# A change to a kernel

A Trainium2 kernel in raw Bass. Each change is traced through the code before it is run; then its result is given, and at the end why.

## The inputs

From the reference program:

~~~python
kernel_name = 'mk_decoder_postln_d2_seqx_r8_03e50f'
~~~

The reference program's inputs, by name, type and shape:

~~~text
x: float32 [128, 64, 128]
ctx_1024: float32 [128, 64, 128]
mask_Bx1xS2_if1: int32 [128, 1, 64]
L0_attn_Wq: float32 [128, 128]
L0_attn_Wk: float32 [128, 128]
L0_attn_Wv: float32 [256, 128]
L0_attn_Wg: float32 [256, 128]
L0_attn_Wgk1: float32 [32, 128]
L0_attn_Wgk2: float32 [128, 32]
L0_attn_bgk2: float32 [128]
L0_attn_Wout: float32 [128, 256]
L0_attn_rms_w: float32 [64]
L0_xattn_Wq: float32 [128, 128]
L0_xattn_bq: float32 [128]
L0_xattn_Wk: float32 [128, 128]
L0_xattn_bk: float32 [128]
L0_xattn_Wo: float32 [128, 128]
L0_xattn_bo: float32 [128]
L0_ffn_w_gate: float32 [512, 128]
L0_ffn_w_up: float32 [512, 128]
L0_ffn_w_down: float32 [128, 512]
L1_attn_W_attn: float32 [128, 384]
L1_attn_b_attn: float32 [384]
L1_attn_W_proj: float32 [128, 128]
L1_attn_b_proj: float32 [128]
L1_attn_temperature: float32 [1]
L1_xattn_Wq: float32 [128, 128]
L1_xattn_Wk: float32 [128, 128]
L1_xattn_Wv: float32 [128, 128]
L1_xattn_Wo: float32 [128, 128]
L1_ffn_base_w: float32 [128, 128]
L1_ffn_base_b: float32 [128]
L1_ffn_lora_A: float32 [128, 8]
L1_ffn_lora_B: float32 [8, 8, 128]
L1_ffn_router_w: float32 [8, 128]
L1_ffn_router_b: float32 [8]
~~~

## The kernel

This version passes the check below. Parts that the changes do not touch are left out, as marked.

~~~python
from contextlib import ExitStack
import numpy as np
import concourse.bass as bass
from concourse import mybir
SUBLAYERS = 6
NSEQ, SEQ, D = 128, 64, 128
P = 128
TILE = 2 * SEQ
NT = NSEQ * SEQ // TILE
G = 4
NG = NT // G
GW = G * TILE
# ... lines 13 to 20 left out
INNER = 512
E, R = 8, 8
LN_EPS = 1e-5
ROUND = float(1.5 * 2 ** 23)
HALF_OFFSET = 1536.0
ROUND_HALF = ROUND + 0x6400 + 512
# ... lines 27 to 33 left out
X = mybir.AxisListType.X
# ... lines 35 to 84 left out
def back(g, p, t, k, groups=NG):
    over, t = (t - k) // G, (t - k) % G
    g, p = g + over, (p + over) % 2
    if not 0 <= g < groups:
        return None
    return g, p, t
class Part:
    def __init__(self, early=None, halves=(), lag=0, parts=2 * G, groups=NG, body=None, drain=None, prepare=None):
        self.early, self.halves, self.lag, self.parts = early, halves, lag, parts
        self.groups, self.body, self.drain, self.prepare = groups, body, drain, prepare or (lambda stage, g: None)
    def ahead(self, t):
        for n in range(t * self.parts // G, (t + 1) * self.parts // G):
            self.early(0, 0, n)
    def slot(self, n):
        for half in self.halves:
            half(n // G, n // G % 2, n % G)
# ... lines 101 to 108 left out
        before = slotted[i - 1] if i else None
        after = slotted[i + 1] if i + 1 < len(slotted) else mix
# ... lines 111 to 127 left out
    before = slotted[-1]
# ... lines 129 to 132 left out
class Counts:
# ... lines 134 to 136 left out
        self.last, self.base, self.adopted = {}, {}, {}
# ... lines 138 to 145 left out
    def freed(self, eng, *banks):
        for name in sorted({self.last[n][0] for n in banks}):
            self.wait(eng, name, max(self.last[n][1] for n in banks if self.last[n][0] == name))
    def __getitem__(self, name):
        return self.adopted[name] if name in self.adopted else self.sems[name]
    def await_tile(self, eng, name, g, t):
        self.wait(eng, name, g * G + (t + 1))
    def await_nth(self, eng, name, g, n, per):
        self.wait(eng, name, g * per + n)
# ... lines 155 to 157 left out
    def free_group(self, eng, name, g, per, turn=2):
        if not (isinstance(g, int) and g < turn):
            self.wait(eng, name, (g - turn) * per + per)
    def free_last(self, eng, name, g, t, k):
        if isinstance(g, int) and g * G + t < k:
            return
        self.wait(eng, name, g * G + (t + 1 - k))
# ... lines 165 to 181 left out
    b.stats = sb("stats", [P, 2, G, 6], F32)
    b.dm, b.sm, b.sv, b.dm2, b.v1, b.v2, b.vv, b.shift = (
        sb(n, [P, G], F32) for n in ("dm", "sm", "sv", "dm2", "v1", "v2", "vv", "shift"))
# ... lines 185 to 189 left out
    c.await_tile(eng, "out_done", g, t)
# ... lines 191 to 202 left out
    c.await_tile(eng, "stats", g, G - 1)
# ... lines 204 to 221 left out
def scalar_normalise(nc, eng, sh, b, c, g, p, t):
    c.await_nth(eng, "rstd", g, NORM_OPS, NORM_OPS)
    nc.scalar.activation(tokens(sh, g, t, 1), b.h[:, p, t, :], ACT.Identity,
                         bias=b.nshift[:, p, t:t + 1], scale=b.rstd[:, p, t:t + 1]).then_inc(c["norm"], 1)
# ... lines 226 to 240 left out
def vector_softmax_in(nc, eng, c, S, mx, pe_in, g, t):
    pp = t % 2
# ... lines 243 to 249 left out
def start_at(nc, ctx, name, base):
    if base > nc.sbuf_base:
        ctx.enter_context(nc.sbuf_tensor(f"{name}_below", [P, (base - nc.sbuf_base) // 4], F32))
def attention_over_keys(nc, sh, ac, am, prev):
    with ExitStack() as ctx:
        b = Shared()
        def sb(name, shape, dt=F32):
            return ctx.enter_context(nc.sbuf_tensor(f"keys_{name}", shape, dt))
        def kept(name, shape, dt=F32):
            return sh.ctx.enter_context(nc.sbuf_tensor(f"keys_{name}", shape, dt, side="right"))
        def bank(name, n=1):
            return ctx.enter_context(nc.psum_tensor(f"keys_{name}", [P, n * 512], F32))
# ... lines 262 to 292 left out
        OB = [bank("O0"), bank("O1")]
# ... lines 294 to 308 left out
        c.last = {**{n: ("sub", 2 * NT) for n in range(4)}, 4: ("v", 4 * NG), 5: ("pT", 4 * NT),
                  6: ("h", 2 * NT), 7: ("h", 2 * NT)}
        stage.normed = lambda eng, g: eng.wait_ge(c["norm"], (g + 1) * G)
        @stage.on("sync")
        def _(sp):
# ... lines 314 to 326 left out
        def _(pool):
            def prepare(stage_, g):
                if stage_ == 2 and 4 <= g < 4 + 2 * G:
                    nc.gpsimd.memset(vz[:, (g - 4) // G, (g - 4) % G, :, :, :], 0.0).then_inc(c["zeros"], 1)
            def early(g, p, part):
# ... lines 332 to 344 left out
            def slot(g, p, t):
# ... lines 346 to 349 left out
        def _(pe):
            def prepare(stage_, g):
# ... lines 352 to 380 left out
            def early(g, p, part):
# ... lines 382 to 447 left out
            def turn(g, p, t, half):
                if g == 0 and t == 0 and half == 0:
                    prev.c.freed(pe, 5)
                if half == 0:
                    c.await_tile(pe, "exp", g, t)
                    c.free_last(pe, "pT", 2 * g, 2 * t, 1)
                else:
                    c.await_nth(pe, "pT", 2 * g, 2 * t + 1, G)
                for j in range(4):
                    last = nc.tensor.transpose(T[:, j * P:(j + 1) * P],
                                               pexp[:, t % 2, (4 * half + j) * P:(4 * half + j + 1) * P],
                                               sh.ident[:, :])
                last.then_inc(c["pT_done"], 1)
            def output(g, p, t):
                c.await_tile(pe, "oT", g, t)
                nc.tensor.matmul(OB[t % 2][:, 2 * P:2 * P + D], oT[:, t % 2, :], wo[0 if g < NG else 1][:, :], start=True, stop=True) \
                    .then_inc(c["out_done"], 1)
# ... lines 465 to 478 left out
        def _(act):
# ... lines 480 to 488 left out
            def early(g, p, part):
# ... lines 490 to 520 left out
            def second(g, p, t):
# ... lines 522 to 525 left out
                if n := back(g, p, t, 0, 2 * NG):
                    gg, _, tt = n
                    if gg == 0 and tt == 0:
                        nc.scalar.preload_act_table_set("exp_and_others")
                    c.await_tile(act, "sub", gg, tt)
# ... lines 531 to 534 left out
        def _(dve):
            def prepare(stage_, g):
                if stage_ == 0 and g == -1:
# ... lines 538 to 543 left out
                    nc.vector.reciprocal(qscale[0][:, :], temp[:, :]).then_inc(c["prep"], 1)
                if stage_ == 0 and g == 0:
                    dve.wait_ge(c["bo"], 1)
                    nc.vector.tensor_tensor(bo[:, :], bo[:, :], OB[1][:, 2 * P:2 * P + D], ALU.add).then_inc(c["bo"], 1)
# ... lines 548 to 559 left out
            def weighted(g, p, t):
                o = OB[t % 2]
                c.await_tile(dve, "pv", g, t)
                c.free_last(dve, "oT", g, t, 2)
                nc.vector.reciprocal(rinv[:, t % 2, :], o[:, P:2 * P]).then_inc(c["rinv"], 1)
# ... lines 565 to 567 left out
            def slot(g, p, t):
# ... lines 569 to 572 left out
                if n := back(g, p, t, 3, 2 * NG):
                    gg, p2, tt = n
                    if tt == 0 and gg < NG:
                        c.await_nth(dve, "xr", gg, 1, 1)
# ... lines 577 to 579 left out
def attention_over_queries(nc, sh, a, prev):
    with ExitStack() as ctx:
        b = Shared()
        LEFT = 3
        def sb(name, shape, dt=F32):
            return ctx.enter_context(nc.sbuf_tensor(f"cross_{name}", shape, dt))
        def kept(name, shape, dt=F32):
            return sh.ctx.enter_context(nc.sbuf_tensor(f"cross_{name}", shape, dt, side="right"))
        def bank(name, n=1):
            return ctx.enter_context(nc.psum_tensor(f"cross_{name}", [P, n * 512], F32))
# ... lines 590 to 610 left out
        OB = bank("O", 2)
        OUT = bank("OUT")
# ... lines 613 to 624 left out
        c.last = {**{n: ("exp", NT) for n in range(4)}, 4: ("v", NG), 5: ("oT", NT), 6: ("oT", NT), 7: ("h", NT)}
        stage.normed = lambda eng, g: eng.wait_ge(c["norm"], (g + 1) * G)
        @stage.on("sync")
        def _(sp):
            for g in range(NG):
                c.free_group(sp, "k_done", g, 1)
                sp.dma_start(cT[:, g % 2, :], a["ctx_T"][:, bass.ds(g * GW, GW)]).then_inc(c[f"ctx{g % 2}"], 16)
        @stage.on("gpsimd")
        def _(pool):
            def early(g, p, part):
# ... lines 635 to 644 left out
            def add_bias(g):
                x = tokens(sh, g).rearrange("q (t d) -> q t d", d=D)
                c.await_nth(pool, "xT_done", g, 1, 1)
                nc.gpsimd.tensor_tensor(x, x, bo[:, :].unsqueeze(1).to_broadcast([P, G, D]), ALU.add) \
                    .then_inc(c["xr"], 1)
            def scale_values(g, p, t):
                pp = t % 2
                c.await_tile(pool, "rinv", g, t)
# ... lines 653 to 657 left out
                nc.gpsimd.tensor_tensor(
                    vz[:, pp, :, :].rearrange("q r (j c) -> q (r j) c", c=40)[:, :, 0:HD],
                    vtok[:, p, t, :].rearrange("q (h c) -> q h c", c=HD),
                    rinv[:, pp, :].unsqueeze(2).to_broadcast([P, H, HD]), ALU.mult).then_inc(c["vz"], 1)
            def halve(g, p, t):
# ... lines 663 to 666 left out
                if n := back(g, p, t, 1):
                    gg, _, tt = n
                    c.await_tile(pool, "exp", gg, tt)
                    c.free_last(pool, "sums", gg, tt, 2)
                    ev = pexp[:, tt, :].rearrange("q (r j k) -> q r j k", r=4, j=QH)[:, 0:LEFT, :, :]
                    nc.gpsimd.tensor_tensor(pairs[:, tt % 2, :, :, :], ev[:, :, :, 0:SEQ // 2], ev[:, :, :, SEQ // 2:],
                                            ALU.add).then_inc(c["paired"], 1)
# ... lines 674 to 682 left out
        def _(pe):
            def project(w, src, name):
                nc.tensor.matmul(E_[:, :], w[:, :], src, start=True, stop=True).then_inc(c[name], 1)
            def early(g, p, part):
# ... lines 687 to 700 left out
                if part == 3:
                    c.await_nth(pe, "qT", g, 1, 1)
                    pe.wait_ge(c[f"ctx{p}"], (g - p) * 8 + 16)
# ... lines 704 to 720 left out
            def weigh(g, p, t):
                if g == 0 and t == 0:
                    prev.c.freed(pe, 5, 6)
                c.await_tile(pe, "vz", g, t)
# ... lines 725 to 734 left out
            def output(g, p, t):
                if g == 0 and t == 0:
                    prev.c.freed(pe, 7)
                c.await_tile(pe, "oT", g, t)
                c.free_last(pe, "h", g, t, 1)
                nc.tensor.matmul(OUT[:, t * D:(t + 1) * D], oT[:, t % 2, :, :].rearrange("q s k -> q (s k)"), wo[:, :],
                                 start=True, stop=True).then_inc(c["out_done"], 1)
# ... lines 742 to 751 left out
        def _(act):
            def early(g, p, part):
# ... lines 754 to 764 left out
                if part == 3:
# ... lines 766 to 768 left out
                    nc.scalar.activation(kT[:, p, :], E_[:, :], ACT.Identity, bias=bk[:, 0:1]).then_inc(c["kT"], 1)
# ... lines 770 to 774 left out
            def first(g, p, t):
                if n := back(g, p, t, 3):
                    gg, _, tt = n
                    c.await_tile(act, "pv", gg, tt)
# ... lines 779 to 782 left out
            def second(g, p, t):
                if n := back(g, p, t, 0):
                    gg, _, tt = n
                    c.await_tile(act, "mx", gg, tt)
# ... lines 787 to 789 left out
                    for r in range(LEFT, 4):
                        for j in range(QH):
                            h = QH * r + j
                            last = nc.scalar.activation(pexp[:, tt, h * SEQ:(h + 1) * SEQ], quads(S)[:, r, j, :], ACT.Exp,
                                                        bias=least[:, tt % 2, h:h + 1], scale=-1.0,
                                                        accum_out=sums[:, tt % 2, h:h + 1])
                    last.then_inc(c["direct"], 1)
                    c.await_tile(act, "sub", gg, tt)
# ... lines 798 to 803 left out
        def _(dve):
            def prepare(stage_, g):
# ... lines 806 to 810 left out
            def invert_sums(g, p, t):
                pp = t % 2
                c.await_tile(dve, "paired", g, t)
                nc.vector.tensor_reduce(sums[:, pp, :].rearrange("q (r j) -> q r j", j=QH)[:, 0:LEFT, :],
                                        pairs[:, pp, :, :, :], X, ALU.add).then_inc(c["sums"], 1)
                c.await_tile(dve, "sums", g, t)
                c.await_tile(dve, "direct", g, t)
                c.free_last(dve, "vz", g, t, 2)
                nc.vector.reciprocal(rinv[:, pp, :], sums[:, pp, :]).then_inc(c["rinv"], 1)
            def slot(g, p, t):
                if n := back(g, p, t, 0):
                    gg, _, tt = n
                    pp = tt % 2
                    c.await_tile(dve, "scores", gg, tt)
                    c.free_last(dve, "direct", gg, tt, 2)
                    m = least[:, pp, :].rearrange("q (r j) -> q r j", j=QH)
                    nc.vector.tensor_reduce(m[:, LEFT:, :], quads(S)[:, LEFT:, :, :], X, ALU.min).then_inc(c["mx"], 1)
                    nc.vector.tensor_reduce(m[:, 0:LEFT, :], quads(S)[:, 0:LEFT, :, :], X, ALU.min).then_inc(c["my"], 1)
                    c.await_tile(dve, "my", gg, tt)
# ... lines 830 to 833 left out
                if n := back(g, p, t, 3):
                    gg, p2, tt = n
                    if tt == 0:
                        c.await_nth(dve, "xr", gg, 1, 1)
# ... lines 838 to 844 left out
def gated_linear_attention(nc, sh, a):
    with ExitStack() as ctx:
        b = Shared()
        def sb(name, shape, dt=F32):
            return ctx.enter_context(nc.sbuf_tensor(f"gla_{name}", shape, dt))
        def bank(name, n=1):
            return ctx.enter_context(nc.psum_tensor(f"gla_{name}", [P, n * 512], F32))
# ... lines 852 to 857 left out
        bias, ones = sb("bias", [3, G, D], BF16), sb("ones", [3, P], BF16)
# ... lines 859 to 882 left out
        b.stats, b.mv = sb("stats", [P, 2, G, 6]), sb("mv", [P, 2, G, 2])
# ... lines 884 to 889 left out
        OB, OUT = bank("OB"), bank("OUT")
# ... lines 891 to 926 left out
        c.last = {**{n: ("at", 2 * NG * AT) for n in range(GH)}, 4: ("ex", NG * G), 5: ("yT", 2 * NG),
                  6: ("yT", 2 * NG), 7: ("h", 2 * NG)}
        stage.normed = lambda eng, g: eng.wait_ge(c["norm"], (g + 1) * G)
        @stage.on("gpsimd")
        def _(pool):
# ... lines 932 to 968 left out
            def norm_scales(g, p):
                c.await_nth(pool, "moments", g, G, G)
# ... lines 971 to 1010 left out
            return Part(body=body, drain=drain)
        @stage.on("tensor")
        def _(pe):
# ... lines 1014 to 1086 left out
            def turn(g, i, bank_):
                await_pair(pe, "yg", g, i, 1, 1)
                for t in range(2):
                    for f in range(2):
                        last = nc.tensor.transpose(bank_[:, t * VW + f * P:t * VW + (f + 1) * P],
                                                   yg[:, i, t, f * P:(f + 1) * P], sh.ident[:, :])
                last.then_inc(c["yT_done"], 1)
            def output(g, i):
# ... lines 1095 to 1100 left out
                last.then_inc(c["out_done"], 1)
# ... lines 1102 to 1176 left out
            return Part(body=body, drain=drain)
        @stage.on("scalar")
        def _(act):
# ... lines 1180 to 1187 left out
            def softplus(g):
# ... lines 1189 to 1194 left out
                nc.scalar.activation(zl[:, :], ze[:, :], ACT.Ln, bias=1.0).then_inc(c["zl"], 1)
# ... lines 1196 to 1242 left out
            def turned(g, i, bank_):
                await_pair(act, "yT_done", g, i, 1, 1)
                free_pair(act, "out_done", g, i, 1, 1)
                nc.scalar.activation(yT[:, i, :, :], bank_[:, :].rearrange("q (t n) -> q t n", n=VW), ACT.Copy) \
                    .then_inc(c["yT"], 1)
            def normalise(g, p, t):
                c.await_nth(act, "rstd", g, 4, 4)
                nc.scalar.activation(tokens(sh, g, t, 1), b.h[:, p, t, :], ACT.Identity,
                                     bias=b.nshift[:, p, t:t + 1], scale=b.rstd[:, p, t:t + 1]).then_inc(c["norm"], 1)
# ... lines 1252 to 1312 left out
            return Part(body=body, drain=drain)
        @stage.on("vector")
        def _(dve):
# ... lines 1316 to 1328 left out
            nc.vector.tensor_scalar(part[:, :], cut0[:, :], sh.ident[0:3, 0:1], None, ALU.mult).then_inc(c["split"], 1)
# ... lines 1330 to 1336 left out
            nc.vector.tensor_copy(bias[:, :, :], b3[:, :].unsqueeze(1).to_broadcast([3, G, D])).then_inc(c["split"], 1)
# ... lines 1338 to 1375 left out
            def sum_squares(g, p, i):
                await_pair(dve, "sq", g, i, 1, 1)
                nc.vector.tensor_reduce(ss[:, p, i * 2 * GH:(i + 1) * 2 * GH],
                                        sq[:, i, :, :].rearrange("q t (h e) -> q (t h) e", h=GH), X, ALU.add) \
                    .then_inc(c["ss"], 1)
            def mean_square(g, p):
                c.await_nth(dve, "ss", g, 2, 2)
                c.free_group(dve, "r", g, R, turn=1)
                nc.vector.tensor_scalar(sse[:, :], ss[:, p, :], 1.0 / GDV, LN_EPS, ALU.mult, ALU.add).then_inc(c["r"], 1)
            def refine_roots(g):
# ... lines 1386 to 1390 left out
                nc.vector.tensor_scalar(r3[:, :], r2[:, :], -0.5, 1.5, ALU.mult, ALU.add).then_inc(c["r"], 1)
                c.await_nth(dve, "r", g, 4, R)
                c.free_group(dve, "y", g, 2, turn=1)
# ... lines 1394 to 1402 left out
            def residual(g, p, i):
                if i == 0:
                    c.free_group(dve, "norm", g, G)
                await_pair(dve, "out_done", g, i, 1, 1)
                nc.vector.tensor_tensor(b.h[:, p, 2 * i:2 * i + 2, :], OUT[:, 0:2 * D].rearrange("q (t d) -> q t d", d=D),
                                        tokens(sh, g, 2 * i, 2).rearrange("q (t d) -> q t d", d=D), ALU.add) \
                    .then_inc(c["h"], 1)
                await_pair(dve, "h", g, i, 1, 1)
                for t in (2 * i, 2 * i + 1):
                    nc.vector.bn_stats(b.stats[:, p, t, :], b.h[:, p, t, :]).then_inc(c["stats"], 1)
            def moments(g, p):
                c.await_nth(dve, "stats", g, G, G)
                c.free_group(dve, "rstd", g, 4)
                for t in range(G):
                    nc.vector.bn_aggr(b.mv[:, p, t, :], b.stats[:, p, t, :]).then_inc(c["moments"], 1)
            def body(g, p, ahead):
# ... lines 1419 to 1424 left out
                if k:
                    residual(g - 2, p, 0)
                if m:
                    place(g, p, 0)
                if k:
                    residual(g - 2, p, 1)
                    moments(g - 2, p)
# ... lines 1432 to 1442 left out
            def drain(n):
                if n == 0:
                    residual(NG - 2, 0, 0)
                    sum_squares(NG - 1, 1, 1)
                    mean_square(NG - 1, 1)
                    residual(NG - 2, 0, 1)
                    moments(NG - 2, 0)
# ... lines 1450 to 1452 left out
                if n == 2:
                    residual(NG - 1, 1, 0)
                    residual(NG - 1, 1, 1)
                    moments(NG - 1, 1)
            return Part(body=body, drain=drain)
        return stage
def quantised_ffn(nc, sh, a, prev):
    with ExitStack() as ctx:
        b = Shared()
        def sb(name, shape, dt=F32):
            return ctx.enter_context(nc.sbuf_tensor(f"ffn_{name}", shape, dt))
        def kept(name, shape, dt=F32):
            return sh.ctx.enter_context(nc.sbuf_tensor(f"ffn_{name}", shape, dt, side="right"))
        def bank(name, dt=F32):
            return ctx.enter_context(nc.psum_tensor(f"ffn_{name}", [P, 512 if dt == F32 else 1024], dt))
        start_at(nc, ctx, "ffn", sh.early_end)
        b.h = sb("h", [P, 2, G, D])
        b.stats = sb("stats", [P, 2, G, 6])
        b.mv = sb("mv", [P, 2, G, 2])
        b.ve, b.rstd, b.shift, b.nshift = (sb(n, [P, 2, G]) for n in ("ve", "rstd", "shift", "nshift"))
        NCH = INNER // P
        wi = [kept(f"wi{i}", [P, INNER], BF16) for i in range(3)]
        wabs, wmean, wscale = kept("wabs", [P, 3]), kept("wmean", [P, 3]), kept("wscale", [P, 3])
        up_down, floor_up = kept("up_down", [P, 1]), kept("floor_up", [P, 1])
        ones = kept("ones", [P, P])
        ident = kept("ident", [P, P], F16)
        back_off = kept("back_off", [P, 1])
        am0, am, xs_ = sb("am0", [P, 2, G]), sb("am", [P, 2, G]), sb("xs_", [P, 2, G])
# ... lines 1481 to 1501 stand in the diff
        NW = 16 * len(loads)
        def low_half(ap):
            return ap.bitcast(F16).rearrange("q (n two) -> q n two", two=2)[:, :, 0]
        stage = Stage(sh, c, loads)
        c.last = {0: ("hh", NT), 1: ("hh", NT), 2: ("hh", NT), 3: ("hh", NT), 4: ("xqT", NG), 5: ("hqT", NT),
                  6: ("h", NT), 7: ("h", NT)}
        stage.normed = lambda eng, g: eng.wait_ge(c["norm"], g + 1)
        @stage.on("gpsimd")
        def _(pool):
            nc.gpsimd.memset(ones[:, :], 1.0).then_inc(c["ones"], 1)
            nc.gpsimd.memset(back_off[:, :], -HALF_OFFSET).then_inc(c["ones"], 1)
            def early(g, p, part):
                if g == 0 and part == 0:
                    pool.wait_ge(c["prep"], 1)
                if part == 0:
                    c.await_nth(pool, "xscale", g, 2, 3)
                    c.free_tile(pool, "sg", g, G - 1)
                    nc.gpsimd.tensor_scalar(gs[:, p, :], am[:, p, :], wmean[:, 0:1], 1.0, ALU.mult, ALU.mult) \
                        .then_inc(c["gs"], 1)
                    c.await_nth(pool, "xscale", g, 3, 3)
                    c.free_group(pool, "xr", g, 1)
                    nc.gpsimd.tensor_tensor(xp[:, p, :].rearrange("q (t d) -> q t d", d=D),
                                            tokens(sh, g).rearrange("q (t d) -> q t d", d=D),
                                            xs_[:, p, :].unsqueeze(2).to_broadcast([P, G, D]), ALU.mult) \
                        .then_inc(c["xp"], 1)
                    c.await_nth(pool, "xp", g, 1, 1)
                    c.free_group(pool, "xqT_done", g, 1)
                    nc.gpsimd.tensor_scalar(xr[:, p, :], xp[:, p, :], 1.0, ROUND_HALF, ALU.mult, ALU.add) \
                        .then_inc(c["xr"], 1)
                if part == 1:
                    nc.gpsimd.tensor_scalar(fl[:, p, :], xs_[:, p, :], floor_up[:, 0:1], 1.0, ALU.mult, ALU.mult) \
                        .then_inc(c["floors"], 1)
# ... lines 1534 to 1564 stand in the diff
                if stage_ == 0 and g == -1:
                    pe.wait_ge(c["ones"], 2)
                    pe.wait_ge(c["wabs"], 3)
                    nc.tensor.matmul(WS[:, 0:3], ones[:, :], wabs[:, :], start=True, stop=True).then_inc(c["wsum"], 1)
                if stage_ == 0 and g == 0:
                    pe.wait_ge(c["wprep"], 2)
            def early(g, p, part):
                if g == 0 and part == 0:
                    pe.wait_ge(c["prep"], 1)
                if g == 0 and part == 2:
                    prev.c.freed(pe, 4)
                if part == 2:
                    c.await_nth(pe, "xr", g, 1, 1)
                    c.free_group(pe, "xqT", g, 1, turn=1)
                    for t in range(G):
                        last = nc.tensor.transpose(XT[:, t * P:(t + 1) * P],
# ... lines 1581 to 1587 stand in the diff
                    c.await_tile(pe, "hr", gg, tt)
                    c.free_last(pe, "hqT", gg, tt, 1)
                    for n_ in range(NCH):
                        last = nc.tensor.transpose(HT[:, n_ * P:(n_ + 1) * P],
                                                   low_half(hr[:, tt % 2, n_ * P:(n_ + 1) * P]), ident[:, :])
                    last.then_inc(c["hqT_done"], 1)
                if n := back(g, p, t, 0):
                    gg, pp, tt = n
                    if gg == 0 and tt == 0:
                        prev.c.freed(pe, 0, 1, 2, 3)
                    c.await_nth(pe, "xqT", gg, 1, 1)
# ... lines 1599 to 1606 stand in the diff
                    for n_ in range(NCH):
# ... lines 1608 to 1614 stand in the diff
                if g == 0 and part == 0:
                    act.wait_ge(c["ones"], 2)
                if part == 2:
                    c.await_nth(act, "xqT_done", g, 1, 1)
                    c.free_group(act, "gu", g, 2 * G)
                    nc.scalar.activation(xqT[:, p, :], XT[:, 0:GW], ACT.Identity, bias=back_off[:, 0:1]) \
                        .then_inc(c["xqT"], 1)
            def normalise(g, p):
                c.await_nth(act, "rstd", g, 3, 3)
                for t in range(G):
                    last = nc.scalar.activation(tokens(sh, g, t, 1), b.h[:, p, t, :], ACT.Identity,
# ... lines 1626 to 1632 stand in the diff
                    nc.scalar.activation(hqT[:, tt % 2, :], HT[:, 0:INNER], ACT.Identity, bias=back_off[:, 0:1]) \
                        .then_inc(c["hqT"], 1)
                if n := back(g, p, t, 0):
                    gg, pp, tt = n
                    if gg == 0 and tt == 0:
                        nc.scalar.preload_act_table_set("silu_and_others")
                    if tt == 0:
                        c.await_nth(act, "gs", gg, 1, 1)
                    c.await_nth(act, "gu", 2 * gg, 2 * tt + 1, G)
# ... lines 1642 to 1650 stand in the diff
                if stage_ == 0 and g == -1:
                    dve.wait_ge(c["weights"], NW)
                    for i in range(3):
                        nc.vector.tensor_reduce(wabs[:, i:i + 1], w[i][:, :], X, ALU.add, apply_absolute_value=True) \
                            .then_inc(c["wabs"], 1)
                    nc.vector.tensor_copy(ident[:, :], sh.ident[:, :]).then_inc(c["wprep"], 1)
                    dve.wait_ge(c["wsum"], 1)
                    nc.vector.tensor_scalar(wmean[:, :], WS[:, 0:3], 1.0 / (D * INNER), 1e-5, ALU.mult, ALU.max) \
                        .then_inc(c["wprep"], 1)
                if stage_ == 0 and g == 4:
                    dve.wait_ge(c["wprep"], 2)
                    nc.vector.reciprocal(wscale[:, :], wmean[:, :]).then_inc(c["wprep"], 1)
                    nc.vector.tensor_scalar(up_down[:, :], wmean[:, 1:2], wmean[:, 2:3], None, ALU.mult) \
                        .then_inc(c["wprep"], 1)
                    dve.wait_ge(c["wprep"], 4)
                    nc.vector.tensor_scalar(floor_up[:, :], wscale[:, 1:2], 1e-5, None, ALU.mult).then_inc(c["wprep"], 1)
                    for i in range(3):
                        nc.vector.tensor_scalar(w[i][:, :], w[i][:, :], wscale[:, i:i + 1], ROUND, ALU.mult, ALU.add) \
# ... lines 1669 to 1674 left out
                    for i in range(3):
                        last = nc.vector.tensor_scalar(wi[i][:, :], w[i][:, :], ROUND, None, ALU.subtract)
                    last.then_inc(c["prep"], 1)
            def early(g, p, part):
                if part != 0:
                    return
                prev.normed(dve, g)
                c.free_group(dve, "gs", g, 1)
                c.free_group(dve, "floors", g, 2)
                c.free_group(dve, "xp", g, 1)
                nc.vector.tensor_reduce(am0[:, p, :], tokens(sh, g).rearrange("q (t d) -> q t d", d=D), X, ALU.max,
                                        apply_absolute_value=True).then_inc(c["xscale"], 1)
                c.await_nth(dve, "xscale", g, 1, 3)
                nc.vector.tensor_scalar(am[:, p, :], am0[:, p, :], 1e-5, 1 / 127.0, ALU.max, ALU.mult) \
                    .then_inc(c["xscale"], 1)
                c.await_nth(dve, "xscale", g, 2, 3)
                nc.vector.reciprocal(xs_[:, p, :], am[:, p, :]).then_inc(c["xscale"], 1)
# ... lines 1692 to 1710 stand in the diff
                if t == 0:
                    c.free_group(dve, "norm", g, 1)
                nc.vector.scalar_tensor_tensor(b.h[:, p, t, :], OUT[t % 2][:, t * D:(t + 1) * D],
                                               ho[:, p, t:t + 1], tokens(sh, g, t, 1), ALU.mult, ALU.add) \
                    .then_inc(c["h"], 1)
            def stats(g, p, t):
                c.await_tile(dve, "h", g, t)
                nc.vector.bn_stats(b.stats[:, p, t, :], b.h[:, p, t, :]).then_inc(c["stats"], 1)
            def moments(g, p):
                c.await_tile(dve, "stats", g, G - 1)
                c.free_group(dve, "rstd", g, 3)
                for t in range(G):
                    nc.vector.bn_aggr(b.mv[:, p, t, :], b.stats[:, p, t, :]).then_inc(c["moments"], 1)
                c.await_nth(dve, "moments", g, G, G)
                nc.vector.tensor_scalar(b.ve[:, p, :], b.mv[:, p, :, 1], LN_EPS, None, ALU.add).then_inc(c["rstd"], 1)
            def shift(g, p):
                c.await_nth(dve, "rstd", g, 2, 3)
# ... lines 1728 to 1738 stand in the diff
                    stats(*out)
                if cur:
# ... lines 1741 to 1747 stand in the diff
        b = Shared()
        def sb(name, shape, dt=F32):
            return ctx.enter_context(nc.sbuf_tensor(f"mix_{name}", shape, dt))
        def kept(name, shape, dt=F32):
            return sh.ctx.enter_context(nc.sbuf_tensor(f"mix_{name}", shape, dt, side="right"))
        def bank(name, n=1):
            return ctx.enter_context(nc.psum_tensor(f"mix_{name}", [P, n * 512], F32))
        W = E + R
        start_at(nc, ctx, "mix", sh.early_end)
        xT = sb("xT", [P, 4, GW])
        b.h = sb("h", [P, 2, G, D])
        b.stats, b.mv = sb("stats", [P, 2, G, 6]), sb("mv", [P, 2, G, 2])
        b.ve, b.rstd, b.shift, b.nshift = (sb(n, [P, 2, G]) for n in ("ve", "rstd", "shift", "nshift"))
# ... lines 1761 to 1764 left out
        bias, ones = kept("bias", [3, 2, D], BF16), kept("ones", [3, P], BF16)
# ... lines 1766 to 1770 left out
        outerT = sb("outerT", [P, 2, 2, TILE])
        SM = [bank(f"SM{i}") for i in range(2)]
        OUT0 = bank("OUT0", 2)
        XT, OT = bank("XT"), bank("OT")
        OUT = [OUT0, bank("OUT1", 2)]
        c = Counts(sh, nc, "mix")
        c.new("weights", "zeros", "split", "scaled")
        c.adopt(sh.counts[0], {
            "xT_done": ("xT_done", NG), "xT": ("xT", NG), "small": ("z_done", NG), "mx": ("za", NG), "lg": ("ze", NG),
            "ee": ("zl", NG), "route": ("g", NG), "outer": ("q_done", NG), "outerT_done": ("qT", NG),
            "outerT": ("k_done", NG), "out_done": ("kT", NG), "h": ("gate", NG), "stats": ("vg", NT),
            "moments": ("ex", NT), "rstd": ("o", 2 * NG), "norm": ("h", 2 * NG)})
# ... lines 1783 to 1792 left out
        def free(eng, name, g, per, turn):
            if g >= turn:
                c.wait(eng, name, (g - turn + 1) * per)
        @stage.on("gpsimd")
        def _(pool):
            nc.gpsimd.memset(ones[:, :], 1.0).then_inc(c["zeros"], 1)
            nc.gpsimd.memset(small_bias[:, :, :], 0.0).then_inc(c["zeros"], 1)
            def norm_scales(g, p):
                c.await_nth(pool, "moments", g, G, G)
                free(pool, "norm", g, G, 2)
                nc.gpsimd.tensor_scalar(b.ve[:, p, :], b.mv[:, p, :, 1], 1.0, LN_EPS, ALU.mult, ALU.add) \
# ... lines 1804 to 1816 left out
            return Part(lambda g, p, n: None, parts=G, body=body)
        @stage.on("tensor")
        def _(pe):
            def enter():
# ... lines 1821 to 1824 left out
                prev.c.freed(pe, 4)
            def turn_x(g):
                prev.normed(pe, NG + g)
                free(pe, "xT", g, 1, 1)
                for t in range(G):
                    last = nc.tensor.transpose(XT[:, t * TILE:(t + 1) * TILE], tokens(sh, g, t, 1), sh.ident[:, :])
                last.then_inc(c["xT_done"], 1)
            def routes(g):
                c.await_nth(pe, "xT", g, 1, 1)
                if g == 0:
                    prev.c.freed(pe, 0, 1)
# ... lines 1836 to 1838 left out
                for t in range(G):
                    last = nc.tensor.matmul(SM[g % 2][:, t * W:(t + 1) * W], xT[:, g % 4, t * TILE:(t + 1) * TILE],
                                            small[:, :], start=False, stop=t == G - 1)
                last.then_inc(c["small"], 1)
            def turn_outer(g, p):
                c.await_nth(pe, "outer", g, 1, 1)
                if g == 0:
                    prev.c.freed(pe, 5)
                free(pe, "outerT", g, 1, 1)
                for i in range(2):
                    last = nc.tensor.matmul(OT[:, i * TILE:(i + 1) * TILE],
# ... lines 1850 to 1852 left out
            def outputs(g, p):
# ... lines 1854 to 1869 left out
                last.then_inc(c["out_done"], 1)
# ... lines 1871 to 1881 left out
        def _(act):
# ... lines 1883 to 1889 left out
            def turned(g, p):
                c.await_nth(act, "outerT_done", g, 1, 1)
                free(act, "out_done", g, 1, 2)
                nc.scalar.activation(outerT[:, p, :, :].rearrange("q i n -> q (i n)"), OT[:, 0:2 * TILE], ACT.Copy) \
                    .then_inc(c["outerT"], 1)
            def normalise(g, p):
                c.await_nth(act, "rstd", g, 4, 4)
                for t in range(G):
                    nc.scalar.activation(tokens(sh, g, t, 1), b.h[:, p, t, :], ACT.Identity,
                                         bias=b.nshift[:, p, t:t + 1], scale=b.rstd[:, p, t:t + 1]).then_inc(c["norm"], 1)
# ... lines 1900 to 1910 left out
        def _(dve):
            def prepare(stage_, g):
                if stage_ == 0 and g == 8:
# ... lines 1914 to 1924 left out
                    nc.vector.tensor_scalar(part[:, :], cut0[:, :], sh.ident[0:3, 0:1], None, ALU.mult).then_inc(c["split"], 1)
# ... lines 1926 to 1933 left out
                    nc.vector.tensor_copy(bias[:, :, :], b3[:, 0:D].unsqueeze(1).to_broadcast([3, 2, D])).then_inc(c["split"], 1)
                    nc.vector.tensor_copy(small_bias[:, :, 0:E], b3[:, D:].unsqueeze(1).to_broadcast([3, G, E])) \
                        .then_inc(c["split"], 1)
            def logits(g):
                c.await_nth(dve, "small", g, 1, 1)
                x = logits_of(g)[:, :, 0:E]
                nc.vector.tensor_reduce(mx[:, :], x, X, ALU.max).then_inc(c["mx"], 1)
# ... lines 1941 to 1943 left out
            def gates(g, p):
                c.await_nth(dve, "ee", g, 1, 1)
                nc.vector.tensor_reduce(esum[:, :], ee[:, :, :], X, ALU.add).then_inc(c["route"], 1)
                c.await_nth(dve, "route", g, 1, 3)
                nc.vector.reciprocal(rm[:, :], esum[:, :]).then_inc(c["route"], 1)
# ... lines 1949 to 1957 left out
            def residual(g, p):
                c.await_nth(dve, "out_done", g, 1, 1)
                free(dve, "norm", g, G, 2)
                nc.vector.tensor_tensor(b.h[:, p, :, :].rearrange("q (b a) d -> q a b d", a=2),
                                        OUT[p][:, :].rearrange("q (a n) -> q a n", n=512)[:, :, 0:2 * D]
                                        .rearrange("q a (b d) -> q a b d", d=D),
                                        tokens(sh, g).rearrange("q (b a d) -> q a b d", a=2, d=D), ALU.add) \
                    .then_inc(c["h"], 1)
                c.await_nth(dve, "h", g, 1, 1)
                for t in range(G):
                    nc.vector.bn_stats(b.stats[:, p, t, :], b.h[:, p, t, :]).then_inc(c["stats"], 1)
            def moments(g, p):
                c.await_nth(dve, "stats", g, G, G)
                free(dve, "rstd", g, 4, 2)
                for t in range(G):
                    nc.vector.bn_aggr(b.mv[:, p, t, :], b.stats[:, p, t, :]).then_inc(c["moments"], 1)
# ... lines 1974 to 1984 left out
def decoder(nc, d, out):
    sh = Shared()
    sh.dram, sh.counts = d, []
    with ExitStack() as ctx:
        sh.ctx = ctx
        def kept(name, shape, dt=F32):
            return ctx.enter_context(nc.sbuf_tensor(name, shape, dt, side="right"))
        sh.xs = kept("xs", [P, NT * D])
        sh.ident = kept("ident_sb", [P, P])
# ... lines 1994 to 2004 left out
        w, bias = d["L1_attn_W_attn"], d["L1_attn_b_attn"]
# ... lines 2006 to 2019 left out
        with nc.Block() as block:
            @block.sync
            def _(sp):
# ... lines 2023 to 2025 left out
                sp.dma_start(sh.ident[:, :], d["ident"]).then_inc(sh.consts, 16)
# ... lines 2027 to 2042 left out
            def _(pool):
# ... lines 2044 to 2046 left out
            def _(pe):
                sequence([stage.programs["tensor"](pe) for stage in stages])
            @block.scalar
            def _(act):
                sequence([stage.programs["scalar"](act) for stage in stages])
            @block.vector
            def _(dve):
# ... lines 2054 to 2059 left out
def lay_out(inputs):
    a = {k: np.asarray(v) for k, v in inputs.items()}
    ctx = a.pop("ctx_1024")
# ... lines 2063 to 2088 left out
~~~

## The check

Each version is built for the chip and then run in the instruction-level simulator with its race detector on. The run must end, and the outputs must be finite and agree with the reference within bounds. A version can fail by a data race, a semaphore race, a deadlock, NaN or inf, wrong values, a read of memory that it has not written, or a refusal by the build. The simulator fills memory that was never written with NaN and refuses most reads of bytes that still belong to an earlier tile.

## Change 1, to the kernel above

~~~diff
--- before.py
+++ after.py
@@ -1481,21 +1481,22 @@
         gs, fl, ud = (sb(n, [P, 2, G]) for n in ("gs", "fl", "ud"))
         xp, xr = sb("xp", [P, 2, GW]), sb("xr", [P, 2, GW])
         xqT = sb("xqT", [P, 2, GW], BF16)
-        sg, hh = sb("sg", [P, 2, INNER]), sb("hh", [P, 2, INNER])
-        hm, h3, hs, ho = (sb(n, [P, 2, G]) for n in ("hm", "h3", "hs", "ho"))
+        sg, hh = sb("sg", [P, 2, INNER]), sb("hh", [P, 4, INNER])
+        hm, h2, h3, hs, ho = (sb(n, [P, 2, G]) for n in ("hm", "h2", "h3", "hs", "ho"))
         hr = sb("hr", [P, 2, INNER])
         hqT = sb("hqT", [P, 2, INNER], BF16)
         sh.ffn_end = nc.sbuf_base
         start_at(nc, ctx, "ffn_w", sh.first_end)
         w = [sb(f"w{i}", [P, INNER]) for i in range(3)]
         assert nc.sbuf_base <= sh.second_end
-        GB, UB = [bank("G0"), bank("G1")], [bank("U0"), bank("U1")]
+        GB = [bank("G0"), bank("G1")]
+        U = ctx.enter_context(nc.psum_tensor("ffn_U", [P, 2 * INNER], F32))
         XT, HT = bank("XT", F16), bank("HT", F16)
         OUT = [bank("OUT0"), bank("OUT1")]
         WS = OUT[1]
         c = Counts(sh, nc, "ffn")
         c.new("out_done", "h", "stats", "moments", "rstd", "norm", "weights", "ones", "wabs", "wsum", "wprep", "prep",
-              "xscale", "gs", "floors", "xp", "xr", "xqT_done", "xqT", "gu", "sg", "hh", "hm", "hscale", "inverse", "ho", "hr",
+              "xscale", "gs", "floors", "xp", "xr", "xqT_done", "xqT", "gu", "sg", "hh", "hm", "floored", "hscale", "inverse", "ho", "hr",
               "hqT_done", "hqT")
         loads = [(w[0][:, :], a["w_gate_T"]), (w[1][:, :], a["w_up_T"]),
                  (w[2][:, :].rearrange("q (n d) -> q n d", n=NCH), a["w_down_T"].rearrange("(n q) d -> q n d", q=P))]
@@ -1534,31 +1535,33 @@
                     nc.gpsimd.tensor_scalar(ud[:, p, :], am[:, p, :], up_down[:, 0:1], 1.0, ALU.mult, ALU.mult) \
                         .then_inc(c["floors"], 1)
             def quantise_inner(g, p, t):
-                s = slice(t, t + 1)
-                if t == 0:
+                s = slice(t - 1, t + 1)
+                if t == 1:
                     c.await_nth(pool, "floors", g, 2, 2)
                 c.await_tile(pool, "hm", g, t)
                 c.free_tile(pool, "inverse", g, t)
-                nc.gpsimd.tensor_scalar(h3[:, p, s], hm[:, p, s], fl[:, p, s], 1 / 127.0, ALU.max, ALU.mult) \
-                    .then_inc(c["hscale"], 1)
+                nc.gpsimd.tensor_tensor(h2[:, p, s], hm[:, p, s], fl[:, p, s], ALU.max).then_inc(c["floored"], 2)
+                c.await_tile(pool, "floored", g, t)
+                nc.gpsimd.tensor_scalar(h3[:, p, s], h2[:, p, s], 1 / 127.0, 1.0, ALU.mult, ALU.mult) \
+                    .then_inc(c["hscale"], 2)
                 c.await_tile(pool, "hscale", g, t)
                 c.free_tile(pool, "h", g, t)
-                nc.gpsimd.tensor_scalar(ho[:, p, s], h3[:, p, s], ud[:, p, s], 1.0, ALU.mult, ALU.mult) \
-                    .then_inc(c["ho"], 1)
+                nc.gpsimd.tensor_tensor(ho[:, p, s], h3[:, p, s], ud[:, p, s], ALU.mult).then_inc(c["ho"], 2)
                 c.await_tile(pool, "inverse", g, t)
-                c.free_last(pool, "hqT_done", g, t, 2)
-                nc.gpsimd.tensor_scalar(hr[:, t % 2, :], hh[:, t % 2, :], hs[:, p, t:t + 1], ROUND_HALF,
-                                        ALU.mult, ALU.add).then_inc(c["hr"], 1)
+                for tt in (t - 1, t):
+                    c.free_last(pool, "hqT_done", g, tt, 2)
+                    nc.gpsimd.tensor_scalar(hr[:, tt % 2, :], hh[:, tt, :], hs[:, p, tt:tt + 1], ROUND_HALF,
+                                            ALU.mult, ALU.add).then_inc(c["hr"], 1)
             def norm_scales(g, p):
                 c.await_nth(pool, "rstd", g, 1, 3)
                 c.free_group(pool, "norm", g, 1)
                 nc.gpsimd.tensor_tensor(b.rstd[:, p, :], b.ve[:, p, :], sh.neg_half[:, :], ALU.pow).then_inc(c["rstd"], 1)
             def slot(g, p, t):
-                if n := back(g, p, t, 1):
+                if (n := back(g, p, t, 1)) and n[2] % 2:
                     quantise_inner(*n)
-                if (n := back(g, p, t, 3)) and n[2] == G - 1:
+                if (n := back(g, p, t, 4)) and n[2] == G - 1:
                     norm_scales(n[0], n[1])
-            return Part(early, (slot,), 3, parts=G)
+            return Part(early, (slot,), 4, parts=G)
         @stage.on("tensor")
         def _(pe):
             def prepare(stage_, g):
@@ -1581,7 +1584,7 @@
                                                    low_half(xr[:, p, t * D:(t + 1) * D]), ident[:, :])
                     last.then_inc(c["xqT_done"], 1)
             def slot(g, p, t):
-                if n := back(g, p, t, 2):
+                if n := back(g, p, t, 3):
                     gg, _, tt = n
                     if gg == 0 and tt == 0:
                         prev.c.freed(pe, 5, 6, 7)
@@ -1599,8 +1602,8 @@
                     c.free_last(pe, "hh", gg, tt, 2)
                     x = xqT[:, pp, tt * TILE:(tt + 1) * TILE]
                     nc.tensor.matmul(GB[tt % 2][:, :], x, wi[0][:, :], start=True, stop=True).then_inc(c["gu"], 1)
-                    nc.tensor.matmul(UB[tt % 2][:, :], x, wi[1][:, :], start=True, stop=True).then_inc(c["gu"], 1)
-                if n := back(g, p, t, 2):
+                    nc.tensor.matmul(U[:, tt % 2 * INNER:(tt % 2 + 1) * INNER], x, wi[1][:, :], start=True, stop=True).then_inc(c["gu"], 1)
+                if n := back(g, p, t, 3):
                     gg, _, tt = n
                     c.await_tile(pe, "hqT", gg, tt)
                     c.free_last(pe, "h", gg, tt, 2)
@@ -1608,7 +1611,7 @@
                         last = nc.tensor.matmul(OUT[tt % 2][:, tt * D:(tt + 1) * D], hqT[:, tt % 2, n_ * P:(n_ + 1) * P],
                                                 wi[2][:, n_ * D:(n_ + 1) * D], start=n_ == 0, stop=n_ == NCH - 1)
                     last.then_inc(c["out_done"], 1)
-            return Part(early, (slot,), 2, parts=G, prepare=prepare)
+            return Part(early, (slot,), 3, parts=G, prepare=prepare)
         @stage.on("scalar")
         def _(act):
             def early(g, p, part):
@@ -1626,7 +1629,7 @@
                                                 bias=b.nshift[:, p, t:t + 1], scale=b.rstd[:, p, t:t + 1])
                 last.then_inc(c["norm"], 1)
             def slot(g, p, t):
-                if n := back(g, p, t, 2):
+                if n := back(g, p, t, 3):
                     gg, _, tt = n
                     c.await_tile(act, "hqT_done", gg, tt)
                     c.free_last(act, "out_done", gg, tt, 2)
@@ -1642,9 +1645,9 @@
                     c.free_last(act, "hh", gg, tt, 2)
                     nc.scalar.activation(sg[:, tt % 2, :], GB[tt % 2][:, :], ACT.Silu,
                                          scale=gs[:, pp, tt:tt + 1]).then_inc(c["sg"], 1)
-                if (n := back(g, p, t, 4)) and n[2] == G - 1:
+                if (n := back(g, p, t, 5)) and n[2] == G - 1:
                     normalise(n[0], n[1])
-            return Part(early, (slot,), 4, parts=G)
+            return Part(early, (slot,), 5, parts=G)
         @stage.on("vector")
         def _(dve):
             def prepare(stage_, g):
@@ -1692,19 +1695,19 @@
             def gate_up(g, p, t):
                 c.await_tile(dve, "sg", g, t)
                 c.await_nth(dve, "gu", 2 * g, 2 * t + 2, G)
-                c.free_last(dve, "hr", g, t, 2)
-                nc.vector.tensor_tensor(hh[:, t % 2, :], UB[t % 2][:, :], sg[:, t % 2, :], ALU.mult) \
-                    .then_inc(c["hh"], 1)
+                c.free_last(dve, "hr", g, t, 4)
+                nc.vector.tensor_tensor(hh[:, t - 1:t + 1, :], U[:, :].rearrange("q (t n) -> q t n", n=INNER), sg[:, :, :],
+                                        ALU.mult).then_inc(c["hh"], 2)
             def largest(g, p, t):
                 c.await_tile(dve, "hh", g, t)
                 c.free_tile(dve, "hscale", g, t)
-                nc.vector.tensor_reduce(hm[:, p, t:t + 1], hh[:, t % 2, :], X, ALU.max, apply_absolute_value=True) \
-                    .then_inc(c["hm"], 1)
+                nc.vector.tensor_reduce(hm[:, p, t - 1:t + 1], hh[:, t - 1:t + 1, :], X, ALU.max,
+                                        apply_absolute_value=True).then_inc(c["hm"], 2)
             def scale_inner(g, p, t):
-                s = slice(t, t + 1)
+                s = slice(t - 1, t + 1)
                 c.await_tile(dve, "hscale", g, t)
                 c.free_tile(dve, "hr", g, t)
-                nc.vector.reciprocal(hs[:, p, s], h3[:, p, s]).then_inc(c["inverse"], 1)
+                nc.vector.reciprocal(hs[:, p, s], h3[:, p, s]).then_inc(c["inverse"], 2)
             def residual(g, p, t):
                 c.await_tile(dve, "out_done", g, t)
                 c.await_tile(dve, "ho", g, t)
@@ -1728,11 +1731,12 @@
                 nc.vector.scalar_tensor_tensor(b.nshift[:, p, :], b.mv[:, p, :, 0], -1.0, b.rstd[:, p, :],
                                                ALU.mult, ALU.mult).then_inc(c["rstd"], 1)
             def slot(g, p, t):
-                cur, out = back(g, p, t, 1), back(g, p, t, 3)
+                cur, out = back(g, p, t, 1), back(g, p, t, 4)
+                cur = cur if cur and cur[2] % 2 else None
                 if cur:
                     gate_up(*cur)
                     largest(*cur)
-                if (n := back(g, p, t, 4)) and n[2] == G - 1:
+                if (n := back(g, p, t, 5)) and n[2] == G - 1:
                     shift(n[0], n[1])
                 if out:
                     residual(*out)
@@ -1741,7 +1745,7 @@
                     scale_inner(*cur)
                 if out and out[2] == G - 1:
                     moments(out[0], out[1])
-            return Part(early, (slot,), 4, parts=G, prepare=prepare)
+            return Part(early, (slot,), 5, parts=G, prepare=prepare)
         return stage
 def lora_mixture(nc, sh, a, prev):
     with ExitStack() as ctx:
~~~

### Trace

1. Hunks in diff order.
   - Allocation: `hh` goes from 2 to 4 slots, `h2` is new, and U0/U1 become one tensor `U` of 1024 fp32. `floored` is a new semaphore.
   - Pool: `quantise_inner` runs on pairs (t odd) with increments of 2. `hr` stays per tile. `norm_scales` moves to back 4 and the lag to 4.
   - PE: down-projection work moves from back 2 to 3, and the up matmul writes half of `U`.
   - ScalarE: `hqT` moves to back 3, `normalise` to 5, lag to 5.
   - DVE: `gate_up`, `largest` and `scale_inner` run on pairs. Residual moves to back 4, `shift` to 5, lag to 5.

2. PSUM. The old order was G0, G1, U0, U1 in banks 0 to 3. Now G0 and G1 are followed by `U` with 1024*4 = 4096 B, which is two banks. XT, HT, OUT0 and OUT1 stay at 4 to 7, so the `c.last` keys still fit. Each up matmul writes 512 fp32 at column 0 or 512, one bank. The DVE read spans two banks; the Trainium skill's advanced-details page says one instruction may read several PSUM banks. `gate_up` has one PSUM input (`U`) and one SBUF input (`sg`), within the limit of one PSUM tensor input. All shapes are [P, 2, 512].

3. Can PE overwrite `U` or G during the pair read? Number tiles n = 4g+t. PE waits `free_last(pe, "hh", gg, tt, 2)`, so hh >= n-1. For n=2 that is 1, and hh steps 0 to 2 only when pair (0,1) completes. For n=3 it is 2. For n=4 it is 3, met only by 4. For n=63 it is 62. No bank of a pair is touched before its read ends. In the other direction, `c.await_nth(dve, "gu", 2 * g, 2 * t + 2, G)` gives 4 for n=1 and 128 for n=63, so both tiles are written.

4. `sg`: ScalarE has the same hh >= n-1 wait, and DVE waits sg >= n+1. With t odd, `sg[:, :, :]` holds t-1 in slot 0 and t in slot 1, matching `U` and `hh[:, t-1:t+1]`. The order is right.

5. `hh` reuse. A pair ending at n overwrites tiles n-5 and n-4. The wait is `c.free_last(dve, "hr", g, t, 4)`, hr >= n-3: n=5 waits 2, n=7 waits 4, n=63 waits 60. `hr` counts single tiles, so tile n-4 has been read. For n=1 and 3 the guard returns, and the slots are fresh.

6. Small vectors. hm, floored, hscale, inverse and ho rise by 2 per pair, giving n+1 at odd n, exactly what `await_tile` asks for. `floored` is awaited before `h2` is read, so the Pool read-after-write is closed. `h2` rewritten two groups later: Pool waits `free_tile(..., "inverse", ...)`, and inverse follows hscale, the reader of `h2`. `hm` is guarded by hscale, which follows floored, its reader. The body of `free_tile` is left out; its passing use is for these same two-group slots. `residual` waits ho >= m+1: for even m, m+2 is the first value that meets it, and it covers both tiles.

7. Numbers. Before: max(hm, fl)/127. Now max, then times 1/127, then times 1.0. `ho` is h3*ud elementwise, where ud was a per-tile scalar. These are the same products. All Pool operands are SBUF fp32 and `max`/`mult` are ordinary ALU ops.

8. `hr` slots. Tile m waits `free_last(pool, "hqT_done", g, tt, 2)`, hqT_done >= m-1. PE still reads `hr[:, tt % 2, ...]` after hr >= m+1. For pair (2,3), tile 3 waits for tile 1's transpose. The pair is issued at Pool slot 4, and PE transposes tile 1 at slot 4, before its gate matmul of tile 4. Is this a cycle? PE slot 4 needs hr >= 2 (Pool slot 2) and hqT >= 1 (ScalarE slot 3), so it is free to run. There is no cycle here.

9. Steady state at even slot s. DVE starts with pair (s-2, s-1), needing gu and sg from slot s-1 and hr tile s-5 from Pool slot s-4. PE's gate matmul of tile s waits for that same pair, which DVE issues first in its slot. DVE residual of s-4 needs PE output s-4, issued at PE slot s-1, which needs hr s-4 from Pool slot s-2. That in turn needs the inverse from DVE slot s-2. At odd s, PE transposes s-3 from pair (s-3, s-2), at Pool slot s-1. Each dependence reaches an earlier slot or an earlier line of the same slot.

10. ScalarE `hqT` of s-3 waits for the PE transpose of slot s, which precedes PE's gate matmul. PE output of s-3 comes after both. `free_last(pe, "h", ..., 2)` needs residual s-5, from DVE slot s-1. This closes too.

11. Normalisation. Moments of group g fall at DVE slot 4g+7 and Pool `norm_scales` at the same slot, waiting on rstd 1. Shift is at DVE slot 4g+8 and `normalise` at ScalarE 4g+8, after its Silu. DVE slot 4g+8 opens with a pair needing sg 4g+7, ScalarE's earlier slot. `b.h` parity p is rewritten at residual slot 4g+12, for group g+2, after the norm wait. The group index with k=5: at t=0, -5//4 = -2 and -5%4 = 3, so over is -2, tile 3, same parity. Group g-2 is right.

12. Drain. The last DVE shift is slot 63+5 = 68 with lag 5; PE ends at 66 with lag 3; Pool at 67 with lag 4. The last pair (62,63) runs at slot 64, inside every lag. How `sequence` interleaves the next stage with these slots is left out. A next-stage `prev.c.freed(pe, 5)` placed before PE's slot 66 would block on hqT = 64, since tile 63's transpose moved from slot 65 to 66. The printed lines do not show such a placement, so this stays a residual deadlock risk.

13. Entry. `prev.c.freed(pe, 5, 6, 7)` now comes one slot later but still before the first HT transpose. Banks 0 to 3 are still guarded at tile 0.

14. Space. `hh` adds 2*512*4 = 4096 B and `h2` adds 32 B, so 4128 B per partition. The left side of ffn is about 33.5 KB plus 6 KB of `w`. The bases `early_end`, `first_end` and `second_end` are left out, so the total and the assert margin cannot be formed. If `ffn_end` passed `first_end`, `w` would shift up, not overlap. One semaphore is added; that total is unprinted too, and `adopt` hints that it is watched.

15. Weighing. Every printed count and slot closes. The riskiest new access is the paired write of `hh`, closed by `c.free_last(dve, "hr", g, t, 4)`; the paired `U` read is closed by PE's hh wait, whose odd thresholds round up to a whole pair. What remains is the unseen drain interleaving, which would show as a deadlock, and the space or semaphore limits. The forecast is a pass.

Verdict before the run: it passes the check (chance of passing: 77 in 100).

### Result

The version was refused by the build.

~~~text
AssertionError: tensor_tensor on nc.gpsimd: max with in0 dt.float32, in1 dt.float32 and out dt.float32 has no Pool-engine datapath: with a floating-point out the Pool engine runs only pow, or add, subtract and mult on floating-point inputs (neuron-cc: NCC_IBIR766 "the Pool engine only supports pow/add/subtract/mult for float TensorTensor", or NCC_IXCG966 / NCC_IXCG083 when in0 is a 32- or 64-bit integer); use nc.vector.tensor_tensor
  line 2049, in _: sequence([stage.programs["gpsimd"](pool) for stage in stages])
  line 119, in sequence: half(g, g % 2, t)
  line 1561, in slot: quantise_inner(*n)
  line 1543, in quantise_inner: nc.gpsimd.tensor_tensor(h2[:, p, s], hm[:, p, s], fl[:, p, s], ALU.max).then_inc(c["floored"], 2)
~~~

## Trying a fix

The message says that a Pool `tensor_tensor` with float32 output runs only pow, add, subtract and mult. Change 1 issues `nc.gpsimd.tensor_tensor(h2[:, p, s], hm[:, p, s], fl[:, p, s], ALU.max)` at line 1543, so the build stops at the first pair. Step 7 took `max` for an ordinary operation there. The passing version took the maximum with `tensor_scalar` and one [P, 1] `fl` operand, but a pair has two different floors per partition, so one such instruction cannot serve both. A repair has to supply both maxima by a legal form. Two single-tile `tensor_scalar` instructions do so on Pool and keep the waits; DVE would need new waits on `floors`. They fuse the 1/127 product, so `h2` and `floored` go. The other printed Pool `tensor_tensor` calls use mult, add or pow.

~~~diff
--- before.py
+++ after.py
@@ -1483,5 +1483,5 @@
         xqT = sb("xqT", [P, 2, GW], BF16)
         sg, hh = sb("sg", [P, 2, INNER]), sb("hh", [P, 4, INNER])
-        hm, h2, h3, hs, ho = (sb(n, [P, 2, G]) for n in ("hm", "h2", "h3", "hs", "ho"))
+        hm, h3, hs, ho = (sb(n, [P, 2, G]) for n in ("hm", "h3", "hs", "ho"))
         hr = sb("hr", [P, 2, INNER])
         hqT = sb("hqT", [P, 2, INNER], BF16)
@@ -1497,5 +1497,5 @@
         c = Counts(sh, nc, "ffn")
         c.new("out_done", "h", "stats", "moments", "rstd", "norm", "weights", "ones", "wabs", "wsum", "wprep", "prep",
-              "xscale", "gs", "floors", "xp", "xr", "xqT_done", "xqT", "gu", "sg", "hh", "hm", "floored", "hscale", "inverse", "ho", "hr",
+              "xscale", "gs", "floors", "xp", "xr", "xqT_done", "xqT", "gu", "sg", "hh", "hm", "hscale", "inverse", "ho", "hr",
               "hqT_done", "hqT")
         loads = [(w[0][:, :], a["w_gate_T"]), (w[1][:, :], a["w_up_T"]),
@@ -1541,8 +1541,7 @@
                 c.await_tile(pool, "hm", g, t)
                 c.free_tile(pool, "inverse", g, t)
-                nc.gpsimd.tensor_tensor(h2[:, p, s], hm[:, p, s], fl[:, p, s], ALU.max).then_inc(c["floored"], 2)
-                c.await_tile(pool, "floored", g, t)
-                nc.gpsimd.tensor_scalar(h3[:, p, s], h2[:, p, s], 1 / 127.0, 1.0, ALU.mult, ALU.mult) \
-                    .then_inc(c["hscale"], 2)
+                for tt in (t - 1, t):
+                    nc.gpsimd.tensor_scalar(h3[:, p, tt:tt + 1], hm[:, p, tt:tt + 1], fl[:, p, tt:tt + 1], 1 / 127.0,
+                                            ALU.max, ALU.mult).then_inc(c["hscale"], 1)
                 c.await_tile(pool, "hscale", g, t)
                 c.free_tile(pool, "h", g, t)
~~~

The two instructions have the form that passed before. Each adds 1 to `hscale`, which reaches t+1 at odd t, the value that both `await_tile` calls ask for; an intermediate odd count releases neither. Each tile keeps its own floor, and `h2` and `floored` free 32 B and one semaphore. The refusal came before the rest was built, so increments of 2, the paired `U` read and the drain order are still untested. These make up the remaining risk; a pass is likely. Chance of passing: 77 in 100.

The patched version deadlocked.

~~~text
DeadlockException: Deadlock detected!
simulate(): machine quiescent with 14 timeline(s) still parked — deadlock:
  Core 0: ACT waits for PE, PE waits for ACT.
  Core 0: ACT is stuck at I-24099 (Activation, kernel.py:516): keys_pT_done (Sem243) is 0 and must be >= 1. PE I-12936 (Matmult, kernel.py:457) would add 1, but comes 4 instructions after I-12932, where PE is stuck; 255 more instructions would add to it.
  Core 0: PE is stuck at I-12932 (EventSemaphore, just before kernel.py:457): ffn_hqT (Sem215) is 63 and must be >= 64. AC
~~~

### A second try, on top of the first

The build now completes: the refused `max` is gone, and the deadlock that step 12 left open shows. PE stands before line 457, in `turn`, where `prev.c.freed(pe, 5)` needs `ffn_hqT` 64 but sees 63. ACT stands at line 516, needing `keys_pT_done` 1, which PE adds only after that wait. The message is cut at ACT's entry; the missing increment is likely tile 63's copy, queued behind line 516. Change 1 moved that copy from ffn slot 65 to 66 with back 3, and residual 63 from 66 to 67. A repair must restore both last slots, because banks 6 and 7 wait for `h` 64. Handling tile 63 in tile 62's slot does that on all engines, keeps the pairs and returns the old lags.

~~~diff
--- before.py
+++ after.py
@@ -89,4 +89,11 @@
         return None
     return g, p, t
+def due(g, p, t, k):
+    n = back(g, p, t, k)
+    if n is None or (n[0] == NG - 1 and n[2] == G - 1):
+        return []
+    if n[0] == NG - 1 and n[2] == G - 2:
+        return [n, (n[0], n[1], G - 1)]
+    return [n]
 class Part:
     def __init__(self, early=None, halves=(), lag=0, parts=2 * G, groups=NG, body=None, drain=None, prepare=None):
@@ -1559,7 +1566,8 @@
                 if (n := back(g, p, t, 1)) and n[2] % 2:
                     quantise_inner(*n)
-                if (n := back(g, p, t, 4)) and n[2] == G - 1:
-                    norm_scales(n[0], n[1])
-            return Part(early, (slot,), 4, parts=G)
+                for n in due(g, p, t, 4):
+                    if n[2] == G - 1:
+                        norm_scales(n[0], n[1])
+            return Part(early, (slot,), 3, parts=G)
         @stage.on("tensor")
         def _(pe):
@@ -1584,6 +1592,5 @@
                     last.then_inc(c["xqT_done"], 1)
             def slot(g, p, t):
-                if n := back(g, p, t, 3):
-                    gg, _, tt = n
+                for gg, _, tt in due(g, p, t, 3):
                     if gg == 0 and tt == 0:
                         prev.c.freed(pe, 5, 6, 7)
@@ -1603,6 +1610,5 @@
                     nc.tensor.matmul(GB[tt % 2][:, :], x, wi[0][:, :], start=True, stop=True).then_inc(c["gu"], 1)
                     nc.tensor.matmul(U[:, tt % 2 * INNER:(tt % 2 + 1) * INNER], x, wi[1][:, :], start=True, stop=True).then_inc(c["gu"], 1)
-                if n := back(g, p, t, 3):
-                    gg, _, tt = n
+                for gg, _, tt in due(g, p, t, 3):
                     c.await_tile(pe, "hqT", gg, tt)
                     c.free_last(pe, "h", gg, tt, 2)
@@ -1611,5 +1617,5 @@
                                                 wi[2][:, n_ * D:(n_ + 1) * D], start=n_ == 0, stop=n_ == NCH - 1)
                     last.then_inc(c["out_done"], 1)
-            return Part(early, (slot,), 3, parts=G, prepare=prepare)
+            return Part(early, (slot,), 2, parts=G, prepare=prepare)
         @stage.on("scalar")
         def _(act):
@@ -1629,6 +1635,5 @@
                 last.then_inc(c["norm"], 1)
             def slot(g, p, t):
-                if n := back(g, p, t, 3):
-                    gg, _, tt = n
+                for gg, _, tt in due(g, p, t, 3):
                     c.await_tile(act, "hqT_done", gg, tt)
                     c.free_last(act, "out_done", gg, tt, 2)
@@ -1645,7 +1650,8 @@
                     nc.scalar.activation(sg[:, tt % 2, :], GB[tt % 2][:, :], ACT.Silu,
                                          scale=gs[:, pp, tt:tt + 1]).then_inc(c["sg"], 1)
-                if (n := back(g, p, t, 5)) and n[2] == G - 1:
-                    normalise(n[0], n[1])
-            return Part(early, (slot,), 5, parts=G)
+                for n in due(g, p, t, 5):
+                    if n[2] == G - 1:
+                        normalise(n[0], n[1])
+            return Part(early, (slot,), 4, parts=G)
         @stage.on("vector")
         def _(dve):
@@ -1731,19 +1737,21 @@
                                                ALU.mult, ALU.mult).then_inc(c["rstd"], 1)
             def slot(g, p, t):
-                cur, out = back(g, p, t, 1), back(g, p, t, 4)
+                cur, outs = back(g, p, t, 1), due(g, p, t, 4)
                 cur = cur if cur and cur[2] % 2 else None
                 if cur:
                     gate_up(*cur)
                     largest(*cur)
-                if (n := back(g, p, t, 5)) and n[2] == G - 1:
-                    shift(n[0], n[1])
-                if out:
+                for n in due(g, p, t, 5):
+                    if n[2] == G - 1:
+                        shift(n[0], n[1])
+                for out in outs:
                     residual(*out)
                     stats(*out)
                 if cur:
                     scale_inner(*cur)
-                if out and out[2] == G - 1:
-                    moments(out[0], out[1])
-            return Part(early, (slot,), 5, parts=G, prepare=prepare)
+                for out in outs:
+                    if out[2] == G - 1:
+                        moments(out[0], out[1])
+            return Part(early, (slot,), 4, parts=G, prepare=prepare)
         return stage
 def lora_mixture(nc, sh, a, prev):
~~~

Pool quantises pair (62, 63) in slot 64. In slot 65 PE and ACT alternate on tiles 62 and 63, so `hqT` reaches 64 in its old slot; residual 63 and moments return to 66, `shift` and `normalise` to 67. PE's output 63 now waits for residual 61 of DVE slot 65, which needs only PE slot 64. The unseen interleaving in `sequence` and any SBUF reuse by the next stage remain the risks; a pass is likelier than not. Chance of passing: 80 in 100.

The patched version passed the check.

The run confirms the two patches together; nothing was run on a chip. They cure both faults. The `tensor_scalar` form is legal, and tile 63 leaves bank 5 one slot earlier. This gives up the two-column maximum and the extra slot for tile 63. Treating every odd tile together with its even partner would also put tile 63 in tile 62's slot, but no run tested that.

The need to restore residual 63 is not proven: the try read a wait on banks 6 and 7 into left-out lines. "needs only PE slot 64" is false, as `residual` also waits for `ho`.

## Why change 1 failed

The build's message gives the first rule. What protected the old line was its one-column slice: `fl[:, p, s]` was a `[P, 1]` scalar, and Pool `tensor_scalar` is accepted with `ALU.max, ALU.mult`. The `ho` line may stay a `tensor_tensor`, because `mult` is in the set.

The second rule concerns two stages that overlap. Each engine runs its program in order, so the last use of a bank must not stand, on any engine, behind an instruction that needs the next stage's first use of that bank. `c.last` ties bank 5 to the last `hqT`. Before the change, tile 63 was turned and copied with back 2, early enough for `turn` in the next stage. Back 3 used up that margin. The place of `turn` among the draining slots is in left-out lines, so the margin itself shows only in the runs: the patched version differs from the deadlocked one in the tail alone.

On a chip. The build refuses this version, so no program exists and nothing reaches a chip.

The trace in hindsight. Step 7 went wrong: "All Pool operands are SBUF fp32 and `max`/`mult` are ordinary ALU ops." It checked memory and dtype, then assumed that an operation legal in one Pool instruction form is legal in another.

The printed code offered a hint, though no proof. The other printed `nc.gpsimd.tensor_tensor` calls use only `ALU.add`, `ALU.mult` and `ALU.pow`. In the printed lines, `ALU.max` on Pool had appeared only inside `tensor_scalar`, in the very line being replaced. That made the new pairing of operation and form the item to question.

Step 12 was right about the drain, down to the bank and the slot, and the first try's run bore it out. It could have weighed the risk higher: `turn` prints `prev.c.freed(pe, 5)` for the very first tile, and only its slot is left out. Step 15 names the paired `hh` write as the riskiest access, yet both faults lay elsewhere.

The recounted values in steps 3 to 6 agree with the code, and the 4128 B of growth in step 14 is right for the version as changed. The patched version keeps the paired `hh` write, the paired `U` read and the increments of 2 on `hh`, `hm`, `inverse` and `ho`, and it passed.

To carry over. When batching columns turns a Pool `tensor_scalar` with a `[P, 1]` operand into a `tensor_tensor`, check the operation against that instruction form. By the build's message, a float-output Pool `tensor_tensor` takes pow, or add, subtract and mult on floating-point inputs, and not max. When a change lengthens a pipeline's lag, check also where its last tile frees each bank against the first use by the stage that overlaps the drain.
